# A change to a kernel

A Trainium2 kernel in raw Bass. Each change is traced through the code before it is run; then its result is given, and at the end why.

## The inputs

From the reference program:

~~~python
kernel_name = 'mk_flamingo_gated_d4_seqx_r8_9209a3'
~~~

The reference program's inputs, by name, type and shape:

~~~text
x: float32 [32, 128, 128]
ctx_768: float32 [32, 128, 96]
mask_BxS2_bk0: bool [32, 128]
g_xattn: float32 [4]
g_ffn: float32 [4]
L0_xattn_Wv: float32 [64, 128]
L0_xattn_bv: float32 [64]
L0_xattn_Wt: float32 [64, 96]
L0_xattn_bt: float32 [64]
L0_ffn_phi: float32 [128, 64, 32]
L0_ffn_W: float32 [64, 128, 128]
L0_ffn_b: float32 [64, 128]
L1_xattn_Wq: float32 [128, 128]
L1_xattn_bq: float32 [128]
L1_xattn_Wk: float32 [96, 128]
L1_xattn_bk: float32 [128]
L1_xattn_Wv: float32 [96, 128]
L1_xattn_bv: float32 [128]
L1_xattn_W1: float32 [128, 256]
L1_xattn_b1: float32 [256]
L1_xattn_W2: float32 [256, 128]
L1_xattn_b2: float32 [128]
L1_ffn_classifier_weight: float32 [40, 128]
L1_ffn_e_score_correction_bias: float32 [40]
L1_ffn_gate_up_proj: float32 [40, 128, 128]
L1_ffn_down_proj: float32 [32, 128, 64]
L2_xattn_ln_x_g: float32 [96]
L2_xattn_ln_x_b: float32 [96]
L2_xattn_ln_l_g: float32 [128]
L2_xattn_ln_l_b: float32 [128]
L2_xattn_qn_g: float32 [64]
L2_xattn_kn_g: float32 [64]
L2_xattn_Wq: float32 [128, 128]
L2_xattn_Wkv: float32 [256, 96]
L2_xattn_Wlkv: float32 [256, 128]
L2_xattn_Wo: float32 [128, 128]
L2_xattn_bo: float32 [128]
L2_ffn_gate_w: float32 [8, 128]
L2_ffn_w1: float32 [8, 128, 128]
L2_ffn_b1: float32 [8, 128]
L2_ffn_w2: float32 [8, 128, 128]
L2_ffn_b2: float32 [8, 128]
L3_xattn_w_q: float32 [128, 1024]
L3_xattn_w_kv: float32 [96, 2048]
L3_xattn_w_out: float32 [1024, 128]
L3_xattn_b_out: float32 [128]
L3_ffn_w_router: float32 [128]
L3_ffn_w_block: float32 [128, 128]
~~~

## The kernel

This version passes the check below. Parts that the changes do not touch are left out, as marked.

~~~python
from contextlib import ExitStack
import numpy as np
import concourse.bass as bass
from concourse import mybir
F32 = mybir.dt.float32
ALU = mybir.AluOpType
ACT = mybir.ActivationFunctionType
AX = mybir.AxisListType
B, S, D, C = 32, 128, 128, 96
G = 4
GROUPS = B // G
PAIRS = GROUPS // 2
# ... lines 13 to 40 left out
    def sem(self, ctx, name):
        handle = self.nc.alloc_semaphore(name)
        self.layer_semaphores.append(handle)
        return handle
# ... lines 45 to 64 left out
def settled(eng, sem, value, passed):
    eng.wait_ge(sem, value)
    eng.sem_inc(passed, 1)
class Norm:
    def __init__(self, core, ctx, layer, bank, width=D, slots=2, source=None):
        self.core, self.nc, self.bank, self.width = core, core.nc, bank, width
# ... lines 71 to 78 left out
        sem = lambda name: core.sem(ctx, f"{layer}_{name}")
# ... lines 80 to 93 left out
        core = self.core
# ... lines 95 to 116 left out
    def scalar_copy(self, act, i, s, it):
        act.wait_ge(self.turned, it + 1)
        self.nc.scalar.activation(self.xT[:, s, :], self.bank[0:self.width, :],
                                  ACT.Copy).then_inc(self.xT_ready, 1)
class Bias:
    def __init__(self, core, ctx, layer, row, gate):
        self.core, self.nc, self.row, self.gate = core, core.nc, row, gate
# ... lines 124 to 131 left out
        i, s, it = at
# ... lines 133 to 170 left out
def layer0_cosine(core, ctxT, wvT, bv, wtT, bt, ahead):
    nc, H, EPS = core.nc, 64, 1e-8
    with ExitStack() as ctx:
        sb = lambda name, shape: core.sbuf("c0_" + name, shape, ctx=ctx)
        sem = lambda name: core.sem(ctx, "c0_" + name)
        bank = [core.psum(ctx, f"c0_bank{k}", [128, 512]) for k in range(8)]
# ... lines 177 to 186 left out
        projected, squared, summed, rooted = (sem(n) for n in ("projected", "squared", "summed", "rooted"))
# ... lines 188 to 190 left out
        with nc.Block() as block:
            @block.sync
            def _(sp):
# ... lines 194 to 196 left out
                with sp.Fori(1, PAIRS) as i:
                    for s in range(2):
                        sp.wait_ge(projected, i * 2 + s - 1)
# ... lines 200 to 207 left out
            def _(dve):
                dve.sem_inc(updated, 2)
# ... lines 210 to 238 left out
            def _(act):
                act.wait_ge(weights, 64)
                def square(at):
                    i, s, it = at
                    act.wait_ge(projected, it + 1)
# ... lines 244 to 261 left out
            def _(pe):
                pe.wait_ge(weights, 64)
                def project(at):
# ... lines 265 to 268 left out
                    nc.tensor.matmul(vps[0:H, :], wv[:, :], norm.xT[:, s, :], start=True,
                                     stop=True).then_inc(projected, 1)
# ... lines 271 to 291 left out
def layer2_attention(core, ctxT, wq, bq, wk, bk, wv, bv_rows, w1, b1, w2, b2_row, head_mask, ahead):
# ... lines 293 to 295 left out
    with ExitStack() as ctx:
        sb = lambda name, shape: core.sbuf("a1_" + name, shape, ctx=ctx)
        sem = lambda name: core.sem(ctx, "a1_" + name)
# ... lines 299 to 331 left out
        with nc.Block() as block:
# ... lines 333 to 344 left out
            def _(pool):
                pool.sem_inc(normalised, 2)
# ... lines 347 to 377 left out
            def _(dve):
                dve.sem_inc(shifts, 2)
# ... lines 380 to 441 left out
            def _(act):
                act.sem_inc(copies, 2)
                act.sem_inc(keeps, 1)
# ... lines 445 to 456 left out
                def copy_turned(at, b, q):
# ... lines 458 to 460 left out
                    nc.scalar.activation(turned[:, b % 2, 4 * q:4 * q + 4].rearrange("p h q -> p (h q)"),
                                         turn_banks[q % 2][:, :], ACT.Copy).then_inc(copies, 1)
                def keep(at, b):
# ... lines 464 to 466 left out
                    nc.scalar.activation(kept[:, b % 2].rearrange("p k q -> p (k q)"), out_bank[:, 0:2 * S],
                                         ACT.Copy).then_inc(keeps, 1)
# ... lines 469 to 507 left out
            def _(pe):
                pe.sem_inc(flips, 2 * QUADS)
                pe.sem_inc(weighed, 2)
# ... lines 511 to 524 left out
                def scores(at, b):
                    i, s, it = at
                    if b == 0:
                        pe.wait_ge(q_ready, it + 1)
                        pe.wait_ge(masked, it * SUB + SUB)
                    pe.wait_ge(shifts, (it * G + b) * 2 + 2)
                    for r in range(QUADS):
                        rows = slice(32 * r, 32 * r + 32)
                        last = nc.tensor.matmul(score_bank[:, 512 * r:512 * r + 512], qT[rows, s, b * S:(b + 1) * S],
                                                km[rows, s, :, b, :], start=True, stop=True)
                    last.then_inc(scored, 1)
# ... lines 536 to 543 left out
                def weigh(at, b):
                    i, s, it = at
                    n = it * G + b
                    pe.wait_ge(keeps, n + 1)
                    if b == 0:
                        pe.wait_ge(v_ready, it + 1)
                    pe.wait_ge(copies, n * QUADS + QUADS + 2)
                    values = v[:, s, b].rearrange("p h e -> p (h e)")
                    masked_ones = ones[:, :, :].rearrange("p k e -> p (k e)")
                    for part in range(2):
                        for k in range(SUB):
                            for r in range(QUADS):
                                first = SUB * STEP * r + 32 * k
                                what = masked_ones[:, 32 * k:32 * k + 32] if part else values[:, first:first + 32]
                                last = nc.tensor.matmul(out_bank[32 * r:32 * r + 32, part * S:part * S + S], what,
                                                        turned[:, b % 2, 4 * r + k, :], start=k == 0, stop=k == SUB - 1)
                    last.then_inc(weighed, 1)
# ... lines 561 to 567 left out
                                     stop=True).then_inc(hidden, 1)
                def mix(at):
                    pe.wait_ge(h_ready, at[2] * 2 + 2)
                    for b in range(G):
                        bs = slice(b * S, (b + 1) * S)
                        for f in range(2):
                            last = nc.tensor.matmul(work_bank[:, bs], hT[:, f, bs], w2_s[:, f, :], start=f == 0,
                                                    stop=f == 1)
                    last.then_inc(mixed, 1)
                project_keys(FIRST, turn_banks[0])
                norm.tensor_turn(pe, *FIRST)
                project_queries(FIRST, turn_banks[1])
                project_values(FIRST, out_bank)
                norm.tensor_turn(pe, *SECOND)
                scores(FIRST, 0)
                scores(FIRST, 1)
                for q in range(QUADS):
                    turn(FIRST, 0, q)
                pe.wait_ge(spread, 2)
                def group(at, before, after, after2):
                    for b in range(G):
                        batch = batch_at(at, after, b + 2)
                        if batch:
                            scores(*batch)
                        weigh(at, b)
                        batch = batch_at(at, after, b + 1)
                        if batch:
                            turn(*batch, 0)
                            turn(*batch, 1)
                        if after and b == 0:
                            pe.wait_ge(norm.xT_ready, after[2] + 1)
                            project_keys(after, work_bank)
                        if after and b == 1:
                            pe.wait_ge(q_ready, after[2] + 1)
                            project_values(after, work_bank)
                        if before and b == 2:
                            hide(before, 1)
                        if after2 and b == 3:
                            pe.wait_ge(*((updated, before[2] + 1) if before else (v_ready, after[2] + 1)))
                            norm.tensor_turn(pe, *after2)
                        if batch:
                            turn(*batch, 2)
                            turn(*batch, 3)
                        if after and b == 0:
                            pe.wait_ge(k_ready, after[2] + 1)
                            project_queries(after, work_bank)
                        if before and b == 1:
                            if after:
                                pe.wait_ge(v_ready, after[2] + 1)
                            hide(before, 0)
                        if before and b == 2:
                            mix(before)
                stream(pe, group)
                for f in range(2):
                    hide(LAST, f)
                mix(LAST)
PAIRED = 2 * G
def pair_at(at, after, p):
    return (at, p) if p < PAIRED else (after, p - PAIRED) if after else None
def layer6_attention(core, ctxT, held):
    nc, HEADS, DH = core.nc, 16, 64
    TILES = HEADS * DH // 128
    PROJECTIONS = 3 * TILES
    with ExitStack() as ctx:
        sb = lambda name, shape: core.sbuf("a3_" + name, shape, ctx=ctx)
        sem = lambda name: core.sem(ctx, "a3_" + name)
        score_bank = core.psum(ctx, "a3_score_bank", [128, 1024])
        turn_bank = core.psum(ctx, "a3_turn_bank", [128, 1024])
        project_banks = [core.psum(ctx, f"a3_project_bank{k}", [128, 512]) for k in range(2)]
        out_bank, mix_bank = core.psum(ctx, "a3_out_bank", [128, 512]), core.psum(ctx, "a3_mix_bank", [128, 512])
        norm = Norm(core, ctx, "a3", mix_bank)
        start_banks = [project_banks[0][:, :], project_banks[1][:, :], turn_bank[:, 0:512], turn_bank[:, 512:1024]]
        wq_s, wk_s, wv_s, wo_s, bo_s = held.tiles
        bias = Bias(core, ctx, "a3", bo_s, 3)
        cT = sb("cT", [C, 2, N])
        qT, kT = sb("qT", [128, 2, TILES, N]), sb("kT", [128, 2, TILES, N])
        v = sb("v", [S, 2, G, HEADS * DH])
        negmax, sums, rsums = sb("negmax", [S, 2, 8]), sb("sums", [S, 2, 8]), sb("rsums", [S, 2, 8])
        probs, turned = sb("probs", [S, 2, 8, S]), sb("probsT", [S, 2, 8, S])
        oT = sb("oT", [128, 2, TILES, S])
# ... lines 648 to 654 stand in the diff
        mixed, updated = sem("mixed"), sem("updated")
        ctx_groups = ctxT.rearrange("c (i s n) -> c i s n", s=2, n=N)
        FIRST, SECOND, LAST = (0, 0, 0), (0, 1, 1), (PAIRS - 1, 1, GROUPS - 1)
        TURN_NORM_AT = 5
        def projection_out(s, n):
            if n < 2 * TILES:
                return (qT, kT)[n % 2][:, s, n // 2, :]
            b, half = divmod(n - 2 * TILES, 2)
            return v[:, s, b, half * 512:half * 512 + 512]
        def projections_of(p):
            return range(3 * p, 3 * p + 3)
        with nc.Block() as block:
            @block.sync
            def _(sp):
                for s in range(2):
                    sp.dma_start(cT[:, s, :], ctx_groups[:, 0, s, :]).then_inc(ctx_landed[s], 16)
                sp.wait_ge(start_projected, PROJECTIONS)
                sp.dma_start(cT[:, 0, :], ctx_groups[:, 1, 0, :]).then_inc(ctx_landed[0], 16)
                sp.wait_ge(projected, PROJECTIONS)
                sp.dma_start(cT[:, 1, :], ctx_groups[:, 1, 1, :]).then_inc(ctx_landed[1], 16)
                with sp.Fori(2, PAIRS) as i:
                    for s in range(2):
                        sp.wait_ge(projected, (i * 2 + s - 2) * PROJECTIONS)
                        sp.dma_start(cT[:, s, :], ctx_groups[:, i, s, :]).then_inc(ctx_landed[s], 16)
            @block.gpsimd
            def _(pool):
                pool.sem_inc(normalised, 2)
                for at in (FIRST, SECOND):
                    norm.gpsimd_rstd(pool, *at)
                def normalise(at, p):
                    n, u = at[2] * PAIRED + p, p % 2
                    pool.wait_ge(inverted, n + 1)
                    nc.gpsimd.tensor_tensor(probs[:, u], probs[:, u],
                                            rsums[:, u, :].unsqueeze(2).to_broadcast([S, 8, S]),
                                            ALU.mult).then_inc(normalised, 1)
                bias.gpsimd_start(pool)
                normalise(FIRST, 0)
                normalise(FIRST, 1)
                def group(at, before, after, after2):
                    for p in range(PAIRED):
                        pair = pair_at(at, after, p + 2)
                        if pair:
                            normalise(*pair)
                        if p == 0:
                            bias.gpsimd_add(pool, at, norm.xn_done)
                        if after2 and p == 2:
                            norm.gpsimd_rstd(pool, *after2)
# ... lines 702 to 707 stand in the diff
                norm.vector(dve, *SECOND)
                dve.wait_ge(held.landed, held.all)
                bias.vector_start()
                def empty_start(n):
                    dve.wait_ge(start_projected, n + 1)
                    nc.vector.tensor_copy(projection_out(0, n), start_banks[n % 4]).then_inc(start_by_dve, 1)
                def shift(at, p):
                    n, u = at[2] * PAIRED + p, p % 2
                    scores = score_bank[:, :].rearrange("p (h k) -> p h k", h=8)
                    dve.wait_ge(scored, n + 1)
                    nc.vector.tensor_reduce(negmax[:, u, :], scores, AX.X, ALU.max, negate=True).then_inc(maxed, 1)
                    dve.wait_ge(flips, n + 1)
                    dve.wait_ge(maxed, n + 1)
                    nc.vector.tensor_tensor(probs[:, u], scores, negmax[:, u, :].unsqueeze(2).to_broadcast([S, 8, S]),
                                            ALU.add).then_inc(shifts, 1)
                def total(at, p):
                    n, u = at[2] * PAIRED + p, p % 2
                    dve.wait_ge(exps, n + 1)
                    nc.vector.tensor_reduce(sums[:, u, :], probs[:, u], AX.X, ALU.add).then_inc(summed, 1)
                    dve.wait_ge(normalised, n + 1)
                    dve.wait_ge(summed, n + 1)
                    nc.vector.reciprocal(rsums[:, u, :], sums[:, u, :]).then_inc(inverted, 1)
                def update(at, b):
                    i, s, it = at
                    x = core.X_groups[:, i, s, b, :]
                    bias.vector_wait(dve, at)
# ... lines 734 to 739 stand in the diff
                shift(FIRST, 1)
                total(FIRST, 0)
                shift(FIRST, 2)
                total(FIRST, 1)
                def group(at, before, after, after2):
                    for p in range(PAIRED):
# ... lines 746 to 751 stand in the diff
                        if p == 0 and before:
                            update(before, G - 1)
                        if p and p % 2 == 0:
                            update(at, p // 2 - 1)
                        if after2 and p == 1:
                            norm.vector_stats(dve, *after2)
                        if after2 and p == 3:
                            norm.vector_normalise(dve, *after2)
                stream(dve, group)
# ... lines 761 to 767 stand in the diff
                def empty_start(n):
                    act.wait_ge(start_projected, n + 1)
                    nc.scalar.activation(projection_out(0, n), start_banks[n % 4], ACT.Copy).then_inc(start_by_act, 1)
# ... lines 771 to 777 stand in the diff
                    nc.scalar.activation(probs[:, u], probs[:, u], ACT.Exp, scale=DH ** -0.5).then_inc(exps, 1)
                def copy_turned(at, p):
                    n, u = at[2] * PAIRED + p, p % 2
                    act.wait_ge(weighed, n + 1)
                    act.wait_ge(flips, n + 3)
                    nc.scalar.activation(turned[:, u].rearrange("p h q -> p (h q)"), turn_bank[:, :],
                                         ACT.Copy).then_inc(copies, 1)
                def keep_out(at, p):
                    n, (b, j) = at[2] * PAIRED + p, divmod(p, 2)
                    act.wait_ge(mixed, at[2] * G + b + 1)
                    act.wait_ge(weighed, n + 3)
                    nc.scalar.activation(oT[:, b % 2, 4 * j:4 * j + 4, :],
                                         out_bank[:, :].rearrange("p (t q) -> p t q", t=4), ACT.Copy).then_inc(oT_ready, 1)
                for n in range(0, PROJECTIONS, 2):
                    empty_start(n)
                norm.scalar_copy(act, *SECOND)
                exponentiate(FIRST, 0)
                exponentiate(FIRST, 1)
                copy_turned(FIRST, 0)
                exponentiate(FIRST, 2)
                def group(at, before, after, after2):
                    for p in range(PAIRED):
                        pair = pair_at(at, after, p + 1)
# ... lines 801 to 814 stand in the diff
            @block.tensor
            def _(pe):
                pe.sem_inc(flips, 2)
                pe.sem_inc(weighed, 2)
                pe.sem_inc(mixed, 2)
                pe.wait_ge(held.landed, held.all)
                def project(s, n, ps):
                    if n < 2 * TILES:
                        w, tokens = ((wq_s, norm.xT), (wk_s, cT))[n % 2]
                        return nc.tensor.matmul(ps, w[:, n // 2 * 128:n // 2 * 128 + 128], tokens[:, s, :],
                                                start=True, stop=True)
                    b, half = divmod(n - 2 * TILES, 2)
                    return nc.tensor.matmul(ps, cT[:, s, b * S:(b + 1) * S], wv_s[:, half * 512:half * 512 + 512],
                                            start=True, stop=True)
                def project_ahead(at, n):
                    i, s, it = at
# ... lines 831 to 838 stand in the diff
                    pe.wait_ge(shifts, it * PAIRED + p + 1)
                    for k in range(4):
                        for r in range(2):
                            rows, tokens = slice(64 * r, 64 * r + 64), slice(b * S, (b + 1) * S)
                            last = nc.tensor.matmul(score_bank[:, (4 * r + k) * S:(4 * r + k + 1) * S],
                                                    qT[rows, s, 4 * j + k, tokens], kT[rows, s, 4 * j + k, tokens],
                                                    start=True, stop=True)
                    last.then_inc(scored, 1)
                def turn(at, p):
                    n, u = at[2] * PAIRED + p, p % 2
                    pe.wait_ge(copies, n + 1)
                    pe.wait_ge(normalised, n + 3)
                    for h in range(8):
                        last = nc.tensor.transpose(turn_bank[:, h * S:(h + 1) * S], probs[:, u, h, :], core.ident[:, :])
                    last.then_inc(flips, 1)
                def weigh(at, p):
                    i, s, it = at
                    n, u, (b, j) = it * PAIRED + p, p % 2, divmod(p, 2)
                    pe.wait_ge(copies, n + 2)
                    pe.wait_ge(oT_ready, n + 1)
                    for k in range(4):
                        for r in range(2):
                            h = 8 * j + 2 * k + r
                            last = nc.tensor.matmul(out_bank[64 * r:64 * r + 64, k * S:(k + 1) * S],
                                                    v[:, s, b, h * DH:(h + 1) * DH], turned[:, u, 4 * r + k, :],
                                                    start=True, stop=True)
                    last.then_inc(weighed, 1)
                def mix(at, b):
                    it = at[2]
                    pe.wait_ge(oT_ready, it * PAIRED + 2 * b + 3)
                    pe.wait_ge(updated, it * G + b + 1)
                    for t in range(TILES):
                        last = nc.tensor.matmul(mix_bank[:, 0:D], oT[:, b % 2, t, :], wo_s[:, t, :], start=t == 0,
                                                stop=t == TILES - 1)
                    last.then_inc(mixed, 1)
                norm.tensor_turn(pe, *FIRST)
                pe.wait_ge(ctx_landed[0], 16)
                pe.wait_ge(norm.xT_ready, 1)
                for n in range(PROJECTIONS):
                    if n >= 4:
                        pe.wait_ge((start_by_act, start_by_dve)[n % 2], (n - 4) // 2 + 1)
                    project(0, n, start_banks[n % 4]).then_inc(start_projected, 1)
                norm.tensor_turn(pe, *SECOND)
                pe.wait_ge(start_by_act, PROJECTIONS // 2)
                pe.wait_ge(start_by_dve, PROJECTIONS // 2)
                for p in range(3):
                    scores(FIRST, p)
                turn(FIRST, 0)
                def group(at, before, after, after2):
                    i, s, it = at
                    for p in range(PAIRED):
                        mine = projections_of(p)
                        pair = pair_at(at, after, p + 1)
                        if pair:
# ... lines 893 to 904 stand in the diff
                        if p and p % 2 == 0:
# ... lines 906 to 916 stand in the diff
                stream(pe, group)
                mix(LAST, G - 1)
def layer7_selected_gelu(core, w_router, w_block, out):
    nc, SELECTED = core.nc, S * 3 // 4
    ROUNDS = SELECTED // 8
    with ExitStack() as ctx:
        sb = lambda name, shape: core.sbuf("f3_" + name, shape, ctx=ctx)
        sem = lambda name: core.sem(ctx, "f3_" + name)
        bank = [core.psum(ctx, f"f3_bank{k}", [128, 512]) for k in range(8)]
        norm = Norm(core, ctx, "f3", bank[0])
        wr, wb = sb("wr", [D, 1]), sb("wb", [D, D])
        scores = sb("scores", [S, B])
        scores_v = scores[:, :].rearrange("p (i s j) -> p i s j", s=2, j=G)
        gelu, diff, gn = sb("gelu", [S, 2, G, D]), sb("diff", [S, B, D]), sb("gated_n", [S, 2, G, D])
        diff_v = diff[:, :, :].rearrange("p (i s j) d -> p i s j d", s=2, j=G)
        cand, top8, selected, pick = sb("cand", [B, 2, S]), sb("top8", [B, 8]), sb("selected", [B, S]), sb("pick", [S, B])
        weights, scored, score_kept, gelu_done, diff_done, updated = (
            sem(n) for n in ("weights", "scored", "score_kept", "gelu_done", "diff_done", "updated"))
        turned, chain, selected_done, selected_turned, pick_done = (
            sem(n) for n in ("scores_turned", "ranking", "selected_done", "selected_turned", "pick_done"))
        gated, finished, stored = sem("gated"), sem("finished"), sem("stored")
        out_groups = out.rearrange("(g j) s d -> s g j d", j=G)
        with nc.Block() as block:
            @block.sync
            def _(sp):
                load(sp, weights, [(wr[:, :], w_router), (wb[:, :], w_block)])
                for g in range(GROUPS):
                    sp.wait_ge(finished, g + 1)
                    sp.dma_start(out_groups[:, g], core.X[:, g * G:g * G + G, :]).then_inc(stored, 16)
                sp.wait_ge(stored, 16 * GROUPS)
            @block.gpsimd
            def _(pool):
                pool.sem_inc(diff_done, 2)
                for it in range(2):
                    norm.gpsimd_rstd(pool, 0, it, it)
                def group(at, before, after, after2):
                    i, s, it = at
                    if after2:
                        norm.gpsimd_rstd(pool, *after2)
                    x = core.X_groups[:, i, s]
                    pool.wait_ge(gated, it + 1)
                    nc.gpsimd.tensor_tensor(x, x, gn[:, s], ALU.add).then_inc(updated, 1)
                    pool.wait_ge(gelu_done, it + 1)
                    nc.gpsimd.tensor_tensor(diff_v[:, i, s], gelu[:, s], norm.xn[:, s], ALU.subtract)\
                        .then_inc(diff_done, 1)
                stream(pool, group)
            @block.vector
            def _(dve):
                norm.vector(dve, 0, 0, 0)
                norm.vector(dve, 0, 1, 1)
                def group(at, before, after, after2):
                    i, s, it = at
                    if after2:
                        norm.vector_stats(dve, *after2)
                    dve.wait_ge(scored, it + 1)
                    nc.vector.tensor_copy(scores_v[:, i, s, :], bank[4 + s][:, 0:G]).then_inc(score_kept, 1)
                    if after2:
                        dve.wait_ge(diff_done, it + 3)
                        dve.wait_ge(gated, it + 1)
                        norm.vector_normalise(dve, *after2)
                stream(dve, group)
                dve.wait_ge(turned, 1)
                nc.vector.tensor_copy(cand[:, 0, :], bank[6][0:B, 0:S]).then_inc(chain, 1)
                for r in range(ROUNDS):
                    dve.wait_ge(chain, 2 * r + 1)
                    nc.vector.max(top8[:, :], cand[:, r % 2, :]).then_inc(chain, 1)
                    dve.wait_ge(chain, 2 * r + 2)
                    nc.vector.match_replace(cand[:, 1 - r % 2, :], top8[:, :], cand[:, r % 2, :], -BIG)\
                        .then_inc(chain, 1)
                dve.wait_ge(chain, 2 * ROUNDS + 1)
                nc.vector.tensor_scalar(selected[:, :], cand[:, ROUNDS % 2, :], -BIG, None, ALU.is_equal)\
                    .then_inc(selected_done, 1)
                dve.wait_ge(selected_turned, 1)
                nc.vector.tensor_scalar(pick[:, :], bank[7][:, 0:B], core.gates[:, 7:8], None, ALU.mult)\
                    .then_inc(pick_done, 1)
                dve.wait_ge(pick_done, 1)
                dve.wait_ge(updated, GROUPS)
                dve.wait_ge(diff_done, GROUPS + 2)
                for b in range(B):
                    last = nc.vector.scalar_tensor_tensor(out=core.X[:, b, :], in0=diff[:, b, :], scalar=pick[:, b:b + 1],
# ... lines 997 to 1000 left out
            def _(act):
                norm.scalar_copy(act, 0, 0, 0)
                norm.scalar_copy(act, 0, 1, 1)
                def group(at, before, after, after2):
# ... lines 1005 to 1007 left out
                    nc.scalar.activation(gn[:, s], norm.xn[:, s], ACT.Copy, scale=core.gates[:, 7:8]).then_inc(gated, 1)
# ... lines 1009 to 1015 left out
            def _(pe):
# ... lines 1017 to 1034 left out
                nc.tensor.transpose(bank[6][0:B, 0:S], scores[:, :], core.ident[:, :]).then_inc(turned, 1)
                pe.wait_ge(selected_done, 1)
                nc.tensor.transpose(bank[7][:, 0:B], selected[:, :], core.ident[0:B, 0:B]).then_inc(selected_turned, 1)
def layer5_experts(core, gate_wT, w1T, b1, w2T, b2, ahead):
# ... lines 1039 to 1041 left out
    with ExitStack() as ctx:
        sb = lambda name, shape: core.sbuf("f2_" + name, shape, ctx=ctx)
        sem = lambda name: core.sem(ctx, "f2_" + name)
        bank = [core.psum(ctx, f"f2_bank{k}", [128, 512]) for k in range(8)]
# ... lines 1046 to 1067 left out
        with nc.Block() as block:
# ... lines 1069 to 1078 left out
            def _(act):
                norm.scalar_copy(act, 0, 0, 0)
                norm.scalar_copy(act, 0, 1, 1)
                def group(at, before, after, after2):
                    i, s, it = at
                    act.wait_ge(norm.xT_ready, it + 1)
                    nc.scalar.activation(xT_groups[:, i, s, :], norm.xT[:, s, :], ACT.Copy).then_inc(all_turned, 1)
# ... lines 1086 to 1090 left out
                for g in range(GROUPS):
                    act.wait_ge(wT_turned, g + 1)
                    nc.scalar.activation(wT[:, g * N:(g + 1) * N], bank[2 + g % 2][0:E, :], ACT.Copy).then_inc(wT_kept, 1)
# ... lines 1094 to 1184 left out
        with nc.Block() as block:
            @block.tensor
            def _(pe):
                pe.sem_inc(mixed, 2)
# ... lines 1189 to 1207 left out
            def _(act):
                act.sem_inc(activated, 2)
# ... lines 1210 to 1217 left out
            def _(dve):
                dve.sem_inc(added, 2)
# ... lines 1220 to 1231 left out
def layer3_experts(core, held, ahead):
    nc, ER, EZ, TOP, I, SCALE = core.nc, 32, 8, 6, 64, 2.5
# ... lines 1234 to 1238 left out
    with ExitStack() as ctx:
        sb = lambda name, shape: core.sbuf("f1_" + name, shape, ctx=ctx)
        sem = lambda name: core.sem(ctx, "f1_" + name)
# ... lines 1242 to 1263 left out
        with nc.Block() as block:
            @block.sync
            def _(sp):
                sp.sem_inc(weighted, 2)
# ... lines 1268 to 1297 left out
            def _(dve):
                dve.sem_inc(gateds, 2)
                dve.sem_inc(updated, 2)
# ... lines 1301 to 1362 left out
            def _(act):
# ... lines 1364 to 1366 left out
                def keep_routing(s, it):
                    act.wait_ge(w_turned, it + 1)
                    nc.scalar.activation(wT[:, s, :], turn_bank[0:ER, :], ACT.Copy).then_inc(wT_ready, 1)
# ... lines 1370 to 1386 left out
            def _(pe):
                pe.sem_inc(downs, KEPT)
# ... lines 1389 to 1428 left out
def layer4_perceiver(core, ctx_nat, lnx_g, lnx_b, lnl_g, lnl_b, q_gamma, k_gamma, held):
# ... lines 1430 to 1432 left out
    with ExitStack() as ctx:
        sb = lambda name, shape, dt=F32: core.sbuf("a2_" + name, shape, dt, ctx=ctx)
        sem = lambda name: core.sem(ctx, "a2_" + name)
        bank = [core.psum(ctx, f"a2_bank{k}", [128, 512]) for k in range(8)]
# ... lines 1437 to 1452 left out
        sc, negmax = sb("scores", [S, 2, H, G, 2 * S]), sb("negmax", [S, H, G])
# ... lines 1454 to 1473 left out
        with nc.Block() as block:
# ... lines 1475 to 1508 left out
            def _(dve):
                dve.sem_inc(updated, 1)
# ... lines 1511 to 1594 left out
            def _(act):
# ... lines 1596 to 1604 left out
                def keep_projections(at):
                    i, s, it = at
                    for b in range(G):
                        act.wait_ge(lat_proj, it * G + b + 1)
                        nc.scalar.activation(qk[:, s, b, 0:2, :].rearrange("p c d -> p (c d)"), lat_bank(b)[:, 0:2 * D],
                                             ACT.Copy)
                        nc.scalar.activation(v[:, s, b, 1, :], lat_bank(b)[:, 2 * D:3 * D], ACT.Copy).then_inc(lat_kept, 1)
                        act.wait_ge(ctx_proj, it * G + b + 1)
                        nc.scalar.activation(qk[:, s, b, 2, :], ctx_bank(b)[:, 0:D], ACT.Copy)
                        nc.scalar.activation(v[:, s, b, 0, :], ctx_bank(b)[:, D:2 * D], ACT.Copy).then_inc(ctx_kept, 1)
# ... lines 1615 to 1620 left out
                def copy_queries_keys(at):
                    i, s, it = at
                    for c, (out, gain) in enumerate(((qT[:, s], q_gain[:, 0:1]), (kT[:, s, :, 1, :], vecs[:, 5:6]),
                                                      (kT[:, s, :, 0, :], vecs[:, 5:6]))):
                        act.wait_ge(qk_turned, it * 3 + c + 1)
                        nc.scalar.activation(out, bank[c % 2][:, :].rearrange("p (b k) -> p b k", b=G), ACT.Copy,
# ... lines 1627 to 1632 left out
                def group(at, before, after, after2):
# ... lines 1634 to 1644 left out
                    for n in (2, 3):
                        act.wait_ge(flips, it * 4 + n + 1)
                        nc.scalar.activation(pT[:, s, n].rearrange("p a k -> p (a k)"), bank[6 + n % 2][:, :], ACT.Copy)\
                            .then_inc(pT_act, 1)
                    act.wait_ge(o_turned, it + 1)
                    nc.scalar.activation(oT[:, s, :], bank[3][:, :], ACT.Copy).then_inc(oT_ready, 1)
# ... lines 1651 to 1654 left out
            def _(pe):
# ... lines 1656 to 1687 left out
                def group(at, before, after, after2):
# ... lines 1689 to 1702 left out
                    def weigh(b):
                        if b < 2:
                            pe.wait_ge(pT_dve, it * 2 + b + 1)
                        else:
                            pe.wait_ge(pT_act, it * 2 + b - 1)
                        for h in range(H):
                            for half in range(2):
                                last = nc.tensor.matmul(bank[2][:, (b * H + h) * DH:(b * H + h + 1) * DH],
                                                        pT[:, s, b, 2 * h + half, :], v[:, s, b, half, h * DH:(h + 1) * DH],
                                                        start=half == 0, stop=half == 1)
                        return last
                    for n in range(4):
                        if n >= 2:
                            weigh(n - 2)
# ... lines 1717 to 1722 left out
                    weigh(2)
                    last = weigh(3)
# ... lines 1725 to 1737 left out
def layer1_soft_moe(core, held, w, bias):
# ... lines 1739 to 1749 left out
    with ExitStack() as ctx:
        sb = lambda name, shape: core.sbuf("f0_" + name, shape, ctx=ctx)
        sem = lambda name: core.sem(ctx, "f0_" + name)
        bank = lambda name: core.psum(ctx, f"f0_{name}_bank", [128, 512])
# ... lines 1754 to 1806 left out
        with nc.Block() as block:
# ... lines 1808 to 1964 left out
            def _(act):
                for g in range(GROUPS):
                    act.wait_ge(turned, g + 1)
                    nc.scalar.activation(xT[:, group(g), :].rearrange("d b t -> d (b t)"), expert_banks[g % 2][:, :],
                                         ACT.Copy).then_inc(xT_ready, 1)
                def step(due, chunk_due, t, i):
                    at = due(COPY)
                    if at:
# ... lines 1973 to 1976 left out
                        nc.scalar.activation(raw[:, m % RING].rearrange("p b n -> p (b n)"), logit_banks[m % 2][:, :],
                                             ACT.Copy).then_inc(raws, 1)
                    at = due(DISPATCH)
                    if at:
# ... lines 1981 to 1984 left out
                        nc.scalar.activation(slots[:, m % KEPT].rearrange("d b n -> d (b n)"), slot_bank[:, :],
                                             ACT.Copy).then_inc(slots_kept, 1)
                    at = due(KEEP_TURNED)
                    if at:
# ... lines 1989 to 1992 left out
                        nc.scalar.activation(backT[:, m % TURNED].rearrange("n b t -> n (b t)"), turn_bank[:, :],
                                             ACT.Copy).then_inc(backT_kept, 1)
# ... lines 1995 to 2133 left out
        core = Core(nc, ctx)
# ... lines 2135 to 2177 left out
~~~

## The check

Each version is built for the chip and then run in the instruction-level simulator with its race detector on. The run must end, and the outputs must be finite and agree with the reference within bounds. A version can fail by a data race, a semaphore race, a deadlock, NaN or inf, wrong values, a read of memory that it has not written, or a refusal by the build. The simulator fills memory that was never written with NaN and refuses most reads of bytes that still belong to an earlier tile. The race detector takes semaphore waits and drains, with what follows from them, as order. Queue order serves between TensorE's matmuls and transposes, except in the row-tile case below; on another engine it does not order a compute instruction's write after an earlier compute instruction's read, whatever the distance. It also counts as data races, when nothing orders them, two engines on one PSUM bank and 32-partition quadrant, reads included; two matmuls from different row tiles of one tiling mode into one bank and quadrant; and two Pool instructions in which different Q7 cores both read or both write the same 16 partitions, the cores being counted from each operand's start partition. A wait on an engine's compute instruction covers its earlier compute instructions. Most reads of SBUF or PSUM bytes last written under another tensor's name are refused, padding included.

## Change 1, to the kernel above

~~~diff
--- before.py
+++ after.py
@@ -648,7 +648,7 @@
         ctx_landed = [sem("ctx_landed0"), sem("ctx_landed1")]
         start_projected, start_by_act, start_by_dve = (
             sem(n) for n in ("start_projected", "start_emptied_by_scalar", "start_emptied_by_vector"))
-        projected, emptied = sem("projected"), sem("emptied")
+        projected, emptied_act, emptied_dve = sem("projected"), sem("emptied_by_scalar"), sem("emptied_by_vector")
         scored, maxed, shifts, exps = sem("scored"), sem("maxed"), sem("shifts"), sem("exps")
         summed, inverted, normalised = sem("summed"), sem("inverted"), sem("normalised")
         flips, copies, weighed, oT_ready = sem("flips"), sem("copies"), sem("weighed"), sem("oT_ready")
@@ -702,6 +702,7 @@
                 stream(pool, group)
             @block.vector
             def _(dve):
+                dve.sem_inc(emptied_dve, PAIRED)
                 dve.sem_inc(shifts, 1)
                 dve.sem_inc(updated, 1)
                 norm.vector(dve, *FIRST)
@@ -734,6 +735,10 @@
                     dve.wait_ge(mixed, it * G + b + 3)
                     nc.vector.scalar_tensor_tensor(out=x, in0=mix_bank[:, 0:D], scalar=core.gates[:, 3:4],
                                                    in1=x, op0=ALU.mult, op1=ALU.add).then_inc(updated, 1)
+                def empty(at, n):
+                    i, s, it = at
+                    dve.wait_ge(projected, (it - 1) * PROJECTIONS + n + 1)
+                    nc.vector.tensor_copy(projection_out(s, n), project_banks[n % 2][:, :]).then_inc(emptied_dve, 1)
                 for n in range(1, PROJECTIONS, 2):
                     empty_start(n)
                 shift(FIRST, 0)
@@ -746,6 +751,8 @@
                         pair = pair_at(at, after, p + 2)
                         if pair:
                             total(*pair)
+                        if after:
+                            empty(after, projections_of(p)[0])
                         pair = pair_at(at, after, p + 3)
                         if pair:
                             shift(*pair)
@@ -761,7 +768,7 @@
                 update(LAST, G - 1)
             @block.scalar
             def _(act):
-                act.sem_inc(emptied, 2)
+                act.sem_inc(emptied_act, 2 * PAIRED)
                 act.sem_inc(copies, 1)
                 act.sem_inc(oT_ready, 1)
                 norm.scalar_copy(act, *FIRST)
@@ -771,7 +778,8 @@
                 def empty(at, n):
                     i, s, it = at
                     act.wait_ge(projected, (it - 1) * PROJECTIONS + n + 1)
-                    nc.scalar.activation(projection_out(s, n), project_banks[n % 2][:, :], ACT.Copy).then_inc(emptied, 1)
+                    nc.scalar.activation(projection_out(s, n), project_banks[n % 2][:, :],
+                                         ACT.Copy).then_inc(emptied_act, 1)
                 def exponentiate(at, p):
                     n, u = at[2] * PAIRED + p, p % 2
                     act.wait_ge(shifts, n + 2)
@@ -801,14 +809,12 @@
                         if pair:
                             copy_turned(*pair)
                         if after:
-                            for n in projections_of(p)[0:2]:
+                            for n in projections_of(p)[1:]:
                                 empty(after, n)
                         pair = pair_at(at, after, p + 3)
                         if pair:
                             exponentiate(*pair)
                         keep_out(at, p)
-                        if after:
-                            empty(after, projections_of(p)[2])
                         if after2 and p == TURN_NORM_AT:
                             norm.scalar_copy(act, *after2)
                 stream(act, group)
@@ -831,8 +837,12 @@
                     if n == 0:
                         pe.wait_ge(ctx_landed[s], i * 16 + 16)
                         pe.wait_ge(norm.xT_ready, it + 1)
-                    pe.wait_ge(emptied, (it - 1) * PROJECTIONS + n + 1)
+                    if n >= 2:
+                        wait_emptied(it, n - 1)
                     project(s, n, project_banks[n % 2][:, :]).then_inc(projected, 1)
+                def wait_emptied(it, n):
+                    pe.wait_ge(emptied_dve, it * PAIRED + (n + 2) // 3)
+                    pe.wait_ge(emptied_act, it * 2 * PAIRED + n - (n + 2) // 3)
                 def scores(at, p):
                     i, s, it = at
                     b, j = divmod(p, 2)
@@ -893,12 +903,6 @@
                             turn(*pair)
                         if after:
                             project_ahead(after, mine[0])
-                        if after and p in (5, 6):
-                            pe.wait_ge(emptied, it * PROJECTIONS + (8, 16)[p - 5] + 2)
-                        pair = pair_at(at, after, p + 3)
-                        if pair:
-                            scores(*pair)
-                        if after:
                             project_ahead(after, mine[1])
                         if p == 0 and before:
                             mix(before, G - 1)
@@ -906,11 +910,16 @@
                             if after2 and p == TURN_NORM_AT + 1:
                                 pe.wait_ge(norm.xT_ready, after2[2] + 1)
                             mix(at, p // 2 - 1)
-                        if p == 0:
-                            pe.wait_ge(emptied, it * PROJECTIONS + 2)
-                        weigh(at, p)
                         if after:
                             project_ahead(after, mine[2])
+                        if after and p in (5, 6):
+                            wait_emptied(it + 1, (8, 16)[p - 5])
+                        pair = pair_at(at, after, p + 3)
+                        if pair:
+                            scores(*pair)
+                        if p == 0:
+                            wait_emptied(it, PROJECTIONS)
+                        weigh(at, p)
                         if after2 and p == TURN_NORM_AT:
                             pe.wait_ge(updated, it * G + 3)
                             norm.tensor_turn(pe, *after2)
~~~

### Trace

1. The diff, hunk by hunk.
 - Hunk 1: semaphore `emptied` becomes `emptied_act` and `emptied_dve`.
 - Hunk 2: Vector gives `emptied_dve` a start of `PAIRED`.
 - Hunk 3: Vector gains `empty(at, n)`, which reads `project_banks[n % 2]` and writes qT, kT or v.
 - Hunk 4: Vector's `group` calls it for `projections_of(p)[0]`, between `total` and `shift`.
 - Hunk 5: Scalar gives `emptied_act` a start of `2 * PAIRED`.
 - Hunk 6: Scalar's `empty` increments `emptied_act`.
 - Hunk 7: Scalar empties `projections_of(p)[1:]` before `exponentiate`; the late third empty goes.
 - Hunk 8: `project_ahead` waits through `wait_emptied(it, n - 1)`, only when `n >= 2`.
 - Hunks 9 and 10: on TensorE, all three projections of a trip move ahead of `scores` and `weigh`; the waits at p 5, 6 and 0 are rewritten.

2. Constants: B = 32, G = 4, GROUPS = 8, PAIRED = 8, TILES = 8, PROJECTIONS = 24. Trip p projects 3p, 3p+1 and 3p+2 of the next group. Vector empties 3p, 8 per group; Scalar empties the other 16. The starts of 8 and 16 therefore stand for group 0, which the `empty_start` calls emptied.

3. Is the formula in `wait_emptied` right? Among projections 0..n-1 those divisible by 3 number (n+2)//3. With n = 1 it gives 1 Vector and 0 Scalar; n = 8 gives 3 and 5; n = 24 gives 8 and 16. For group 1 the bases are 8 and 16, equal to the starts. The count is exact: `wait_emptied(it, n)` means that the first n projections of group `it` are out.

4. Does the wait for n >= 2 protect the bank? Projection n reuses the bank of n-2, and `wait_emptied(it, n - 1)` covers 0..n-2. At n = 2 of group 1 it asks Vector for 9 and Scalar for 16, so projection 0 is out. At n = 23 it covers 0..21. This closes inside a group.

5. What protects n = 0 and n = 1? From group 2 on, their banks were last used by n = 22 and n = 23 of the group before, both Scalar's (`projections_of(7)[1:]`). The removed line waited for `(it - 1) * PROJECTIONS + n + 1` with a start of 2, so n = 0 waited for the preceding group's 22 and n = 1 for its 23. The new code has no such wait for n < 2.

6. Does another wait come first? Take TensorE at the end of group 0, p = 7. `project_ahead` of 21, 22 and 23 of group 1 waits at most for 0..21. Then comes `scores` of pair 2 of group 1, and `weigh(at, 7)`. In group 1, p = 0, the order is `turn` of pair 1, `project_ahead(after, 0)`, `project_ahead(after, 1)`, `mix`, `project_ahead(after, 2)`, `scores`, and only then `wait_emptied(it, PROJECTIONS)`. The full wait stands after both writes. `project_ahead(after, 2)` would also ask Scalar for 32, but it too follows them.

7. Can an indirect order cover it? Each wait ahead of the write is tested, for it = 1.
 - `turn` of pair 1 has n = 9 and waits `copies` >= 10. With a start of 1 that is `copy_turned` of pair 8, which Scalar issues in trip p = 7 of group 0 before `empty` of 22 and 23. Covering earlier instructions reaches only 19 and 20.
 - `normalised` >= 12, with a start of 2, is `normalise` of pair 9. It needs `exps` of pair 9, which Scalar issued at p = 6 of group 0, again ahead of the empties of 22 and 23. Vector's `total` of pair 9 stands at p = 7 before its own `empty`.
 - `scores` at p = 7 has pair index 10 and waits `shifts` >= 11, which is shift 9, a Vector instruction of p = 6.
 - `weigh(at, 7)` waits `copies` >= 9 and `oT_ready` >= 8, both earlier on Scalar.
 - For n = 0, `norm.xT_ready` >= 3 comes from `scalar_copy` at p = 5 of group 0, and `ctx_landed` follows a DMA that waits only for `projected`, a count of matmuls.

 None follows Scalar's reads of 22 and 23.

8. Could loop structure add a barrier? The `stream` helper is left out. Groups run in twos through `i` and `s`, and nothing printed puts a barrier between the two. The verdict rests on the printed waits.

9. What do the accesses do? The matmul for n = 0 of group 2 writes all 128 partitions of `project_banks[0]`, 512 fp32, a whole bank. Scalar's activation for 22 of group 1 reads the same bank and partitions. The Trainium skill's PSUM page states that the hardware does not arbitrate: a TensorE write beside a ScalarE read in one bank and quadrant raises a collision and mostly gives the reader wrong data. Projection 23 against n = 1 is the same on bank 1.

10. Is a deadlock met before that? At trip p, projection 3p+2 needs 3p emptied by Vector. Vector reaches it after `total` of pair p+2, whose scores were issued in trip p-1. Projection 3p+1 needs 3p-1, emptied by Scalar in trip p-1 before `exponentiate`. The `copy_turned` ahead of the next empties needs `turn` of p+1, issued first in trip p. `mix` of p//2-1 needs `keep_out` of pair p-1 and an older update. No cycle shows.

11. Other new accesses. Vector may read PSUM and write SBUF, so its copy is legal. Its write into slot s of qT, kT or v could meet old reads, but it waits for `projected` of a matmul issued after `weigh(..., 7)` of that slot's previous group, and the Trainium skill says that matmuls complete in program order. Scores of pairs 0 and 1 of the next group need projections 0..7 and 8..15, covered by 8 and 16 at p = 5 and 6. Each new semaphore is incremented by one engine with exact counts. These close.

12. Weighing: the missing order between Scalar's emptying of projections 22 and 23 and TensorE's projections 0 and 1 of the following group holds on every schedule, as nothing orders the pair. It first arises at group 1, p = 0. Wrong values could follow, but the detector would name the unordered bank access first. The forecast is a data race on the projection banks.

Verdict before the run: it fails with a data race (chance of passing: 4 in 100).

### Result

The version failed with a data race.

~~~text
PsumBankConflict: PSUM bank conflict (core 0): PE WRITE(a3_project_bank0) and the earlier Activation READ(a3_project_bank0) both use PSUM bank 4, partitions 0-31, and nothing orders them: the earlier instruction is Activation instruction #1930 and engine PE is only synchronized with Activation instructions through #1929.
Prior Instruction I-16827 : ACT Activation wait:S[a3_projected]>=23 out=[dt.float32@a3_v_set+7168:[[8192, 128], [1, 512]]] in=[dt.float32@a3_project_bank0_set:[[512, 128], [1, 512]], 0, 1, 0] func=ActivationFunctionType.Copy  update:S[a3_emptied_by_scalar]++1
Current Instruction I-17899 :  PE Matmult wait:S[a3_xT_ready]>=3 out=[dt.float32@a3_project_bank0_set:[[512, 128], [1, 512]]] in=[dt.float32@a3_xT_set:[[1024, 128], [1, 512]], dt.float32@a3_wq_set:[[1024, 128], [1, 128]]] start_tensor_calc=True stop_tensor_calc=True tile_size=(128, 128) tile_position=(0, 0)  update:S[a3_projected]++1
~~~

## Trying a fix

Steps 5 to 7 already found this fault. The earlier Activation read, waiting `a3_projected` >= 23, is group 1's projection 22 leaving `project_banks[0]`; the current PE write, waiting `a3_xT_ready` >= 3, is projection 0 of group 2. A repair must supply the previous-group wait.

~~~diff
--- before.py
+++ after.py
@@ -840,4 +840,6 @@
                     if n >= 2:
                         wait_emptied(it, n - 1)
+                    else:
+                        wait_emptied(it - 1, PROJECTIONS - 1 + n)
                     project(s, n, project_banks[n % 2][:, :]).then_inc(projected, 1)
                 def wait_emptied(it, n):
~~~

For n = 0 of group 2 the new wait asks Vector for 16 and Scalar for 31, which covers projection 22 of group 1; n = 1 asks Scalar for 32, covering 23. For group 1 the starts of 8 and 16 satisfy it. Scalar reaches both reads after `copy_turned` of pair 8, whose `turn` precedes the wait on TensorE, so no cycle shows. The remaining risk is a fault in left-out lines that this race hid. Chance of passing: 90 in 100.

The patched version passed the check.

The pass bears out the forecast: the new waits order both early projections and bring no cycle in the simulator; the patched version was not run on a chip. The patch is a cure and keeps the split between the engines. For n = 0 it also waits for projections 1, 3 and so on up to 21, which lie in the other bank, as the single `emptied` count did. Those waits add nothing new, as projection 23 of the previous group already waited for 0..21. The printed code also shows another place to mend, not run: at p = 0, `wait_emptied(it, PROJECTIONS)` could stand before the first `project_ahead`, since it asks for the same 16 and 32 when `it` is 1.

## Why change 1 failed

The deciding rule is the one that the message applies and that the Trainium skill's PSUM page gives: two engines may not touch one bank and quadrant unordered. Before the change, the single `emptied` wait, which had no test on n, held these two matmuls back too. That page says that the chip does not arbitrate, so an overlap harms a run there as well (not run).

The trace in hindsight. Step 5, with steps 6 and 7, decided it, and the limit #1929 in the message fits step 7's `copies` >= 10. The recount finds one slip, which changes nothing: for group 2 the DMA behind `ctx_landed` waits for `start_projected`, not for `projected` as step 7 says; both count matmuls. Step 8 left the part of `stream` open; the message settles that it orders nothing here. The pass of the patched version supports, in the simulator, steps 10 and 11 on deadlock and the other new accesses.

To carry over. When one counted wait is split by engine and guarded by an index test, check what protects the first uses of each bank in the next round against the last reads of the previous round, at the point where the write is issued.
